# A change to a kernel

A Trainium2 kernel in raw Bass. Each change is traced through the code before it is run; then its result is given, and at the end why.

## The inputs

From the reference program:

~~~python
kernel_name = 'mk_xattn_ffn_d1_seqx_r4_ab06d1'
~~~

The reference program's inputs, by name, type and shape:

~~~text
x: float32 [4, 1024, 256]
ctx_1024: float32 [4, 64, 256]
mask_Bx1xSxS2_ik1: int32 [4, 1, 1024, 64]
L0_xattn_Wq: float32 [256, 256]
L0_xattn_bq: float32 [256]
L0_xattn_Wk: float32 [256, 16]
L0_xattn_bk: float32 [16]
L0_xattn_Wv: float32 [256, 16]
L0_xattn_bv: float32 [16]
L0_xattn_Wo: float32 [256, 256]
L0_xattn_bo: float32 [256]
L0_ffn_mix_kernel: float32 [3, 256]
L0_ffn_W1: float32 [9, 256, 64]
L0_ffn_b1: float32 [9, 64]
L0_ffn_W2: float32 [9, 64, 256]
L0_ffn_b2: float32 [9, 256]
L0_ffn_Wo1: float32 [256, 64]
L0_ffn_bo1: float32 [64]
L0_ffn_Wo2: float32 [64, 9]
L0_ffn_bo2: float32 [9]
L0_ffn_gamma: float32 [256]
L0_ffn_beta: float32 [256]
~~~

## The kernel

This version passes the check below. Parts that the changes do not touch are left out, as marked.

~~~python
from contextlib import ExitStack
import numpy as np
import concourse.bass as bass
from concourse import mybir
F32 = mybir.dt.float32
F32R = mybir.dt.float32r
BF16 = mybir.dt.bfloat16
I32 = mybir.dt.int32
ALU = mybir.AluOpType
ACT = mybir.ActivationFunctionType
AX = mybir.AxisListType
P = 128
B, S, D = 4, 1024, 256
SK = 64
H, DK = 16, 16
NPATH, DM = 9, 64
CH = 512
NJ = S // CH
NT = CH // P
KD = D // P
NPAIR = H // 2
NM = 5
EPS = 1e-5
MASKED = -float(2.0 ** 100)
C_ID = 0
C_IB = C_ID + P
C_D4 = C_IB + P // 2
C_D2 = C_D4 + 4 * SK
C_MI = C_D2 + 2 * SK
C_SM = C_MI + CH // 2
C_E = C_SM + 2 * P // 2
C_VM = C_E + NPAIR * 32
C_IO = C_VM + 32
C_LO = C_IO + NPATH
C_LB = C_LO + 1
C_CST = C_LB + 1
# ... lines 37 to 42 left out
def constants():
# ... lines 44 to 46 left out
    c[:, C_ID:C_ID + P] = np.eye(P)
    c[:, C_IB:C_IB + P // 2] = as_bf16(np.eye(P))
    c[:, C_D4:C_D4 + 4 * SK] = (r % 64) // DK == hk // SK
# ... lines 50 to 61 left out
    c[:, C_LB:C_LB + 1] = np.where(r < DM + NPATH, 0, -1)
    c[:, C_IO:C_IO + NPATH] = np.arange(NPATH) - NPATH
    return c
def layer_program(nc, x, ctx, mask, Wq, bq, Wk, bk, Wv, bv, Wo, bo, mixk, W1, b1, W2, b2,
                  Wo1, bo1, Wo2, bo2, gamma, beta, consts, out):
    with ExitStack() as stack:
        def sb(name, shape, dt=F32):
            return stack.enter_context(nc.sbuf_tensor(name, shape, dt))
# ... lines 70 to 72 left out
        cst = sb("cst", [P, C_CST])
# ... lines 74 to 78 left out
        wo2 = sb("wo2", [P, NPATH])
# ... lines 80 to 86 left out
        bo2s = sb("bo2s", [P, NPATH])
# ... lines 88 to 94 left out
        kst, ksth, kstl = sb("kst", [P, 2 * SK]), sb("ksth", [P, 2 * SK], F32R), sb("kstl", [P, 2 * SK], F32R)
# ... lines 96 to 102 left out
        mT = sb("mT", [P, NJ, CH], BF16)
# ... lines 104 to 109 left out
        qr, ql = sb("qr", [P, KD, CH], F32R), sb("ql", [P, KD, CH], F32R)
        mx = sb("mx", [P, NT, H])
        nm = sb("nm", [P, NT, 4, 2 * H], BF16)
        nmT = sb("nmT", [P, CH], BF16)
# ... lines 114 to 120 left out
        x1 = sb("x1", [P, NJ, NT, D])
        xh2 = sb("xh2", [P, NJ, NT, D])
        x2T = sb("x2T", [P, KD, S + 2])
        xm = sb("xm", [P, KD, CH])
        xmh, xml = sb("xmh", [P, KD, S], F32R), sb("xml", [P, KD, S], F32R)
        edge = sb("edge", [P, KD, 3])
        hs = sb("hs", [P, NM, CH])
        h4s = sb("h4s", [P, CH])
        hmh, hml = sb("hmh", [P, NM, CH], F32R), sb("hml", [P, NM, CH], F32R)
        lhh, lhl = sb("lhh", [P, NM - 1, CH], F32R), sb("lhl", [P, NM - 1 - KD, CH], F32R)
        wq32 = h4s[:, :].rearrange("p (c n) -> p c n", c=KD)
        hs_flat = hs[:, :, :].rearrange("p m t -> p (m t)")
        w1_32 = hs_flat[:, 0:KD * NM * P].rearrange("p (c n) -> p c n", c=KD)
        w2_32 = hs_flat[:, KD * NM * P:KD * NM * P + NM * D].rearrange("p (m n) -> p m n", m=NM)
# ... lines 135 to 141 stand in the diff
        bc32 = y[:, 0, :].rearrange("p (c n) -> p c n", c=KD)
        b2_32 = y[DM:DM + 2 * NPATH, 1, :]
        ps = stack.enter_context(nc.psum_tensor("ps", [P, 8, CH], F32))
        ident = cst[:, C_ID:C_ID + P]
        ident_b = cst[:, C_IB:C_IB + P // 2].bitcast(BF16)
        mask_ident = cst[:, C_MI:C_MI + CH // 2].bitcast(BF16)
        max_rows = cst[:, C_SM:C_SM + 2 * SK].bitcast(BF16)
        def bf16_bank(bank):
            return ps[:, bank, 0:CH // 2].bitcast(BF16)
        s_ident, s_rows, s_cst = sem("identity_loaded"), sem("score_constants_loaded"), sem("other_constants_loaded")
        s_ctx, s_wk, s_wq = sem("context_loaded"), sem("key_value_weights_loaded"), sem("wq_loaded")
        s_bq = sem("bq_loaded")
        s_wo_in, s_wf = sem("wo_loaded"), sem("ffn_weights_loaded")
        s_x = [sem(f"x_loaded{j}") for j in range(NJ)]
# ... lines 156 to 174 left out
        s_sn, s_mx = sem("scores_for_max"), sem("max_taken")
        s_nmh, s_nm = sem("negmax_hi"), sem("negmax_split")
        s_nTp, s_nT = sem("negmaxT_in_psum"), sem("negmaxT_copied")
        s_st, s_e = sem("scoresT_in_psum"), sem("exp_done")
        s_o, s_dn, s_osb = sem("pv_in_psum"), sem("denominators_in_psum"), sem("pv_copied")
# ... lines 180 to 187 left out
        s_f, s_fa, s_fv = sem("ffn_slot_filled"), sem("ffn_slot_read_by_act"), sem("ffn_slot_read_by_dve")
        s_th = sem("tanh_taken")
        s_gsum, s_gmax, s_gcand, s_oh = sem("gate_sum"), sem("gate_max"), sem("gate_cand"), sem("onehot")
        s_x1b, s_yg, s_yo = sem("x1_plus_beta"), sem("times_gamma"), sem("out_ready")
        s_lf, s_lfa, s_lfv = sem("last_ffn_filled"), sem("last_ffn_read_by_act"), sem("last_ffn_read_by_dve")
        s_hb, s_lhb, s_b2h = sem("last_path_hi_below_lo"), sem("last_chunk_last_path_hi_below_lo"), sem("b2_hi")
        s_lhh, s_lhl, s_lones = sem("last_selected_hi"), sem("last_selected_lo"), sem("last_b2_selector_ones")
        s_lyg, s_lx1b, s_lyo = sem("last_times_gamma"), sem("last_x1_plus_beta"), sem("last_out_ready")
        s_tb, s_tn, s_tg, s_ty = sem("tail_bias"), sem("tail_normalised"), sem("tail_times_gamma"), sem("tail_out_ready")
        s_xh2f, s_hh, s_hl = sem("xh2_kept"), sem("selected_hi"), sem("selected_lo")
        s_out = [sem(f"out_stored{j}") for j in range(NJ)]
        def at(b, per_row, n):
            return b * per_row + n
        xr = x.rearrange("b (j k p) d -> p b j k d", p=P, k=NT)
# ... lines 202 to 207 stand in the diff
            return slice(64 * a, 64 * a + 64)
        def banks_for_max(n, f):
            return (6, 2) if n and not f else (2, 4)
        def row_broadcast(vec, n, parts=P):
            return vec.rearrange("(o n) -> o n", o=1).broadcast_to([parts, n])
        HALVES = ((0, 1), (2, 3))
        LAST_GROUPS = ((0, 1), (2,), (3,))
        BEFORE_TAIL = NJ * (B - 1)
        TAIL_LN = (ln3, ln2)
        NFA, NFV, NU = NM, NM + 3, 2 * NM + 3
        class Path:
            def __init__(self, filled, read_by_act, read_by_dve, hi_done, lo_done, hi_below):
                self.s_f, self.s_fa, self.s_fv, self.s_hh, self.s_hl = filled, read_by_act, read_by_dve, hi_done, lo_done
                self.s_hb = hi_below
            def filled(self, b, j, use):
                return self.count(b, j, NU, self.uses.index(use) + 1)
# ... lines 224 to 227 left out
        class Usual(Path):
# ... lines 229 to 234 left out
            def bank(self, j, use):
                return 6 + (j * NU + self.uses.index(use)) % 2
# ... lines 237 to 244 left out
            def hi_below(self):
                return hml[DM:, NM - 1, :]
# ... lines 247 to 251 left out
        class Last(Path):
            uses = ["h4", "h0", "h1", "gate", "h2", "h3", "rep0", "rep1", "rep2", "rep3", "rep4", "w2a", "w2b", "w2c"]
            banks = {"h4": 4, "h0": 0, "h1": 1, "h2": 2, "h3": 3, "gate": 5, "rep0": 0, "rep1": 1, "rep2": 2, "rep3": 3,
# ... lines 255 to 259 left out
            def bank(self, j, use):
                return self.banks[use]
# ... lines 262 to 267 left out
            def lo(self, m, r):
                return qr[0:r, m, :] if m < KD else lhl[0:r, m - KD, :] if m < 4 else xTl[0:r, 0, :]
            def hi_below(self):
                return xTl[DM:, 0, :]
            def x(self, k):
                group = [k in tiles for tiles in self.w2].index(True)
                i = self.w2[group].index(k)
                return ps[:, self.banks[("w2a", "w2b", "w2c")[group]], i * D:(i + 1) * D]
# ... lines 276 to 278 left out
        def rows_of(m):
            return P if m < 4 else DM + 2 * NPATH
        def lo_rows_of(m):
            return P if m < 4 else DM
        block = stack.enter_context(nc.Block())
        @block.sync
        def _(sp):
            def load(dst, src, s):
                sp.dma_start(dst, src).then_inc(s, 16)
            load(cst[:, C_ID:C_D4], consts[:, C_ID:C_D4], s_ident)
            load(xin[:, 0], xr[:, 0, 0], s_x[0])
            load(min_[:, 0], mr[:, 0, 0], s_m[0])
            load(cst[:, C_D4:C_E], consts[:, C_D4:C_E], s_rows)
# ... lines 292 to 302 left out
            def load_ffn_weights():
                for c in range(KD):
                    load(w1_32[:, c, 0:NPATH * DM].rearrange("p (n m) -> p n m", n=NPATH),
                         W1[:, c * P:(c + 1) * P, :].rearrange("n p m -> p n m"), s_wf)
                load(w1_32[:, :, NPATH * DM:], Wo1.rearrange("(c p) m -> p c m", p=P), s_wf)
                load(w2_32[:, 0:4, :], W2[0:8].rearrange("(t a) m d -> (a m) t d", a=2), s_wf)
                load(w2_32[0:DM, 4, :], W2[8], s_wf)
                load(w2_32[DM:, 4, :], W2[8], s_wf)
                for i in range(2):
                    load(y[DM + i * NPATH:DM + (i + 1) * NPATH, 1, :], b2, s_wf)
                load(wo2[DM:, :], Wo2, s_wf)
                load(b1s[:, 0:4], b1[0:8].rearrange("(t a) m -> (a m) t", a=2), s_wf)
                load(b1s[0:DM, 4:5], b1[8].rearrange("(m o) -> m o", o=1), s_wf)
                load(b1s[DM:, 4:5], bo1.rearrange("(m o) -> m o", o=1), s_wf)
                load(bo2s[:, :], row_broadcast(bo2, NPATH), s_wf)
# ... lines 318 to 322 left out
            load(cst[:, C_E:], consts[:, C_E:C_CST], s_cst)
# ... lines 324 to 336 left out
            for half in range(2):
                h = slice(2 * half, 2 * half + 2)
                sp.wait_ge(s_ty, half + 1)
                sp.dma_start(outr[:, B - 1, 0, h], y[:, h, :]).then_inc(s_out[0], 16)
                sp.wait_ge(s_lyo, half + 1)
                sp.dma_start(outr[:, B - 1, 1, h], last_y[:, h, :]).then_inc(s_out[1], 16)
            sp.wait_ge(s_out[0], 16 * (B - 1) + 32)
            sp.wait_ge(s_out[1], 16 + 16 * (B - 1) + 32)
        @block.tensor
        def _(pe):
            def two_pass(out_, lhs, rhs):
                for i in range(2):
                    for k in range(KD):
                        nc.tensor.matmul(out_, lhs[i](k), rhs(k), start=(i == 0 and k == 0), stop=False)
            def third_pass(out_, lhs, rhs):
# ... lines 352 to 357 stand in the diff
                for b in range(B):
                    for k in range(KD):
                        i = (k * B + b) * SK
                        mm = nc.tensor.transpose(ps[:, 3, i:i + SK], ctx_in[:, b, k * P:(k + 1) * P], ident[0:SK, 0:SK])
                mm.then_inc(s_setup_pe, 1)
            def keys():
                pe.wait_ge(s_setup_v, 2)
                pe.wait_ge(s_wk, 16 * WK_LOADS)
                for k in range(KD):
                    mm = nc.tensor.matmul(ps[:, 4, 0:B * SK].rearrange("p (b s) -> p b s", b=B), wk8[:, k, :],
                                          ctxT[:, k, :, 0, :], start=(k == 0), stop=(k == KD - 1))
                mm.then_inc(s_setup_pe, 1)
            def values():
                for b in range(B):
                    for k in range(KD):
                        mm = nc.tensor.matmul(ps[:, 1, b * DK:(b + 1) * DK], ctxT[:, k, b, :, :], wv[:, k, :],
                                              start=(k == 0), stop=(k == KD - 1))
                mm.then_inc(s_setup_pe, 1)
            def mask_transposed(b, j, mask_bank):
                pe.wait_ge(s_mb, at(b, NJ, j + 1))
                if mask_bank == 2:
                    pe.wait_ge(s_mx, at(b, NJ * NT, j * NT))
                else:
                    pe.wait_ge(s_setup_v, 4)
                for k in range(NT):
                    mm = nc.tensor.transpose(bf16_bank(mask_bank)[:, k * P:(k + 1) * P], mb[:, k, :, :], ident_b)
                mm.then_inc(s_mTp, 1)
            def t1(b, j, bank, mask_bank=2):
                first = (b, j) == (0, 0)
                if first:
                    pe.wait_ge(s_ln1d, 1)
# ... lines 389 to 396 stand in the diff
                    if bank == 0:
                        pe.wait_ge(s_x2T, at(b, NJ * KD, (j - 2) * KD + c + 1))
                    for k in range(NT):
                        mm = nc.tensor.transpose(ps[:, bank + c, k * P:(k + 1) * P], xh1[:, k, c * P:(c + 1) * P], ident)
                    mm.then_inc(s_xTp, 1)
                if first:
                    mask_transposed(b, j, mask_bank)
            def wq(b, j, bank, first_f=False):
                pe.wait_ge(s_xTl, at(b, NJ, j + 1))
                if first_f:
                    pe.wait_ge(s_x1, at(b, 2 * NJ, 2 * j - 2))
                elif bank == 0:
                    pe.wait_ge(s_x2T, at(b, NJ * KD, (j - 1) * KD))
# ... lines 410 to 413 left out
            def scores_for_max(b, j, k, banks):
                if k == 0:
                    pe.wait_ge(s_qr, at(b, NJ, j + 1))
                    pe.wait_ge(s_km, at(b, 3, 1))
                    pe.wait_ge(s_mT, at(b, NJ, j + 1))
                if banks[k % 2] == 2 and k < 2:
                    pe.wait_ge(s_rd, at(b, NJ, j))
                if banks[k % 2] == 4 and k < 2:
                    pe.wait_ge(s_oT, at(b, 2 * NJ, 2 * j))
                if banks[k % 2] == 6 and k < 2:
                    pe.wait_ge(s_q, at(b, NJ * KD, (j + 1) * KD))
                if k >= 2:
                    pe.wait_ge(s_mx, at(b, NJ * NT, j * NT + k - 1))
                ks = slice(k * P, (k + 1) * P)
                bank = banks[k % 2]
                for a in range(2):
                    r = half_rows(a)
                    nc.tensor.matmul(ps[:, bank + a, :], mT[r, j, ks], mask_ident[r, :], start=True, stop=False)
                for m in range(KD):
                    for a in range(2):
                        r = half_rows(a)
                        mm = nc.tensor.matmul(ps[:, bank + a, m * 256:(m + 1) * 256], qr[r, m, ks], kmx[r, :],
                                              start=False, stop=(m == KD - 1))
                mm.then_inc(s_sn, 1)
            def negmax_transposed(b, j, bank, n):
                pe.wait_ge(s_nm, at(b, NJ, j + 1))
                if n:
                    pe.wait_ge(s_q, at(b, NJ * KD, (j + 1) * KD))
                for k in range(NT):
                    mm = nc.tensor.transpose(bf16_bank(bank)[:, k * P:(k + 1) * P], nm[:, k, :, :], ident_b)
                mm.then_inc(s_nTp, 1)
            def scores_transposed(b, j, t, front):
                if t == 0:
                    if front:
                        pe.wait_ge(s_mT, at(b, NJ, j + 2))
                    else:
                        pe.wait_ge(s_nT, at(b, NJ, j + 1))
# ... lines 451 to 472 stand in the diff
                if front and f:
                    pe.wait_ge(s_q, at(b, NJ * KD, (j + 2) * KD))
# ... lines 475 to 480 stand in the diff
                                              start=True, stop=True)
                mm.then_inc(s_o, 1)
                for p in range(NPAIR):
                    for k in range(NT):
                        mm = nc.tensor.matmul(ps[32 * k:32 * k + 32, 2, 0:P], cst[:, C_E + 32 * p:C_E + 32 * p + 32],
                                              e[:, p, k * P:(k + 1) * P], start=(p == 0), stop=(p == NPAIR - 1))
                mm.then_inc(s_dn, 1)
            def spread(b, j):
                pe.wait_ge(s_rd, at(b, NJ, j + 1))
                pe.wait_ge(s_osb, at(b, NJ, j + 1))
                for c in range(KD):
                    for k in range(NT):
                        mm = nc.tensor.matmul(ps[:, SPREAD_BANKS[k], c * P:(c + 1) * P], bc[quarter(k), c, :],
                                              rDs[quarter(k), :], start=True, stop=True)
                mm.then_inc(s_bc, 1)
            def project_out(b, j, tiles):
                pe.wait_ge(s_oT, at(b, 2 * NJ, 2 * j + tiles[0] // 2 + 1))
                for k in tiles:
                    for c in range(KD):
                        mm = nc.tensor.matmul(ps[:, k // 2, (k % 2) * D:(k % 2 + 1) * D], osb[:, c, k * P:(k + 1) * P],
                                              wo[:, c, :], start=(c == 0), stop=(c == KD - 1))
                mm.then_inc(s_wo, 1)
            def t2(b, j, bank=0):
# ... lines 504 to 507 left out
                for c in range(KD):
                    for k in range(NT):
                        mm = nc.tensor.transpose(ps[:, bank + c, k * P:(k + 1) * P], xh2[:, j, k, c * P:(c + 1) * P], ident)
                    mm.then_inc(s_x2p, 1)
            def take_slot(b, j, use, L):
                if L is last:
# ... lines 514 to 516 left out
                    elif use[:3] == "rep":
# ... lines 518 to 524 left out
                else:
                    before = j * NU + L.uses.index(use) - 2
# ... lines 527 to 543 left out
            def gate(b, j, L=usual):
                o = take_slot(b, j, "gate", L)
                pe.wait_ge(s_th, at(b, NJ, j + 1))
                for k in range(NT):
                    mm = nc.tensor.matmul(o[:, k * NPATH:(k + 1) * NPATH], thT[DM:, k * P:(k + 1) * P],
                                          wo2[DM:, :], start=True, stop=True)
                mm.then_inc(L.s_f, 1)
            def rep(b, j, m, L=usual):
                o = take_slot(b, j, f"rep{m}", L)
                if m == 0:
                    pe.wait_ge(s_oh, at(b, NJ, j + 1))
                for k in range(NT):
                    ks = slice(k * P, (k + 1) * P)
                    for a in range(2):
                        p = 2 * m + a
                        if p < NPATH:
# ... lines 560 to 566 stand in the diff
                use, i = ("w2a", "w2b", "w2c")[group], L.w2[group].index(k)
                if i == 0 and terms == "hi":
                    take_slot(b, j, use, L)
                o = ps[:, L.bank(j, use), i * D:(i + 1) * D]
                ks = slice(k * P, (k + 1) * P)
                for m in range(NM):
                    r = rows_of(m)
                    if terms == "hi":
                        if k == 0:
                            pe.wait_ge(L.s_hh, L.count(b, j, NM, m + 1))
                        if m < 4:
                            nc.tensor.matmul(o, L.hi(m, r)[:, ks], w2h[:, m, :], start=(m == 0), stop=False)
                        nc.tensor.matmul(o, L.hi(m, r)[:, ks], w2l[0:r, m, :], start=False, stop=False)
                    else:
# ... lines 581 to 584 left out
                        mm = nc.tensor.matmul(o, L.lo(m, P)[:, ks], w2h[:, m, :], start=False, stop=(m == NM - 1))
                if k == L.w2[group][-1] and terms == "lo":
                    mm.then_inc(L.s_f, 1)
            def w2_tiles(b, j, tiles, L=usual):
                for k in tiles:
                    w2_product(b, j, k, "hi", L)
                    w2_product(b, j, k, "lo", L)
            def step(n, front, f, after, late=None):
                banks = banks_for_max(n, f)
                fb = 0 if f else 6
                if n:
                    scores_transposed(*n, 0, front)
                if late:
                    wq(*front, fb, f)
                    t2(*late, 6 if f else 0)
                    scores_transposed(*n, 1, front)
# ... lines 601 to 606 stand in the diff
                    wq(*front, fb)
                if not n:
                    values()
                if f:
                    w1(*f, 1)
                    gate(*f)
                if n:
                    pv(*n, front, f)
                if f:
                    rep(*f, 0)
                    w1(*f, 2)
# ... lines 618 to 623 stand in the diff
                if n:
# ... lines 625 to 634 stand in the diff
                    scores_for_max(*front, 3, banks)
                if not n:
                    wq(*after, fb)
                if n:
# ... lines 639 to 650 stand in the diff
                    w2_product(*f, 2, "hi")
                    w2_product(*f, 0, "lo")
                    w2_tiles(*f, (1,))
                    w2_product(*f, 2, "lo")
# ... lines 655 to 661 stand in the diff
                    t2(*n)
                if f and not front:
                    w2_tiles(*f, (3,))
# ... lines 665 to 670 stand in the diff
            pe.wait_ge(s_wql, 1)
            pe.wait_ge(s_rows, 16)
            step(None, (0, 0), None, (0, 1))
            pe.wait_ge(s_cst, 16)
            pe.wait_ge(s_bcr, 1)
            pe.wait_ge(s_wo_in, 32)
            step((0, 0), (0, 1), None, (1, 0))
            step((0, 1), (1, 0), None, (1, 1), (0, 0))
            for done in (s_w1h, s_w1l, s_w2h, s_w2l):
                pe.wait_ge(done, 1)
            for r in range(1, B - 1):
                step((r, 0), (r, 1), (r - 1, 0), (r + 1, 0), (0, 1) if r == 1 else None)
                step((r, 1), (r + 1, 0), (r - 1, 1), (r + 1, 1))
            step((B - 1, 0), (B - 1, 1), (B - 2, 0), None)
# ... lines 685 to 692 left out
            rep(*f0, 0, behind)
            rep(*f0, 1, behind)
            w1(*f1, 4, last)
            rep(*f0, 2, behind)
            w1(*f1, 0, last)
            rep(*f0, 3, behind)
            w1(*f1, 1, last)
            rep(*f0, 4, behind)
# ... lines 701 to 703 left out
            for m in range(NM):
                rep(*f1, m, last)
# ... lines 706 to 708 left out
        def _(act):
# ... lines 710 to 726 left out
            def mask_copy(b, j, mask_bank):
                act.wait_ge(s_mTp, at(b, NJ, j + 1))
                nc.scalar.activation(mT[:, j, :], bf16_bank(mask_bank), ACT.Copy).then_inc(s_mT, 1)
            def copies_t1(b, j, bank, first=False, mask_bank=2):
                if not first:
                    act.wait_ge(s_st, at(b, NJ * NPAIR, (j - 1) * NPAIR))
                    mask_copy(b, j, mask_bank)
# ... lines 734 to 737 left out
                if first:
                    mask_copy(b, j, mask_bank)
            def q_copy(b, j, bank):
                if (b, j) == (0, 0):
                    act.wait_ge(s_bq, 16)
                act.wait_ge(s_st, at(b, NJ * NPAIR, j * NPAIR))
                for m in range(KD):
                    act.wait_ge(s_qp, at(b, NJ * KD, j * KD + m + 1))
                    nc.scalar.activation(q[:, m, :], ps[:, bank + m, :], ACT.Identity, bias=bqs[:, m:m + 1]).then_inc(s_q, 1)
            def q_round(b, j):
                act.wait_ge(s_q, at(b, NJ * KD, (j + 1) * KD))
                nc.scalar.activation(qr[:, :, :], q[:, :, :], ACT.Copy).then_inc(s_qr, 1)
            def maxima(b, j, bank):
                act.wait_ge(s_nTp, at(b, NJ, j + 1))
                act.wait_ge(s_st, at(b, NJ * NPAIR, j * NPAIR))
                nc.scalar.activation(nmT[:, :], bf16_bank(bank), ACT.Copy).then_inc(s_nT, 1)
            def softmax_exp(b, j, half):
# ... lines 755 to 762 stand in the diff
                nc.scalar.activation(osb[:, :, :], ps[:, 0:2, :], ACT.Copy).then_inc(s_osb, 1)
            def copy_t2(b, j, bank=0):
                act.wait_ge(s_xm, at(b, NJ * KD, 0))
                for c in range(KD):
                    act.wait_ge(s_x2p, at(b, NJ * KD, j * KD + c + 1))
                    nc.scalar.activation(x2T[:, c, 1 + j * CH:1 + (j + 1) * CH], ps[:, bank + c, :], ACT.Copy).then_inc(s_x2T, 1)
            def layernorm1_apply(b, j):
                act.wait_ge(s_xTp, at(b, NJ * KD, j * KD))
                act.wait_ge(s_ln1b, at(b, NJ, j + 1))
                for k in range(NT // 2 if (b, j) == (0, 0) else NT):
                    a = nc.scalar.activation(xh1[:, k, :], xin[:, j, k, :], ACT.Identity,
                                             bias=ln1[5][:, k:k + 1], scale=ln1[7][:, k:k + 1])
                a.then_inc(s_ln1, 1)
            def layernorm2_apply(b, j):
# ... lines 777 to 789 left out
            def hidden(b, j, m, L=usual):
# ... lines 791 to 794 left out
                if m == 4:
# ... lines 796 to 798 left out
                    nc.scalar.activation(thT[DM:, :], ps[DM:, bank, :], ACT.Tanh, bias=b1s[DM:, 4:5]).then_inc(s_th, 1)
                    nc.scalar.activation(L.h(4, slice(0, DM)), ps[0:DM, bank, :], ACT.Identity,
                                         bias=b1s[0:DM, 4:5]).then_inc(L.s_fa, 1)
# ... lines 802 to 806 left out
            def selected_hi(b, j, m, L=usual):
# ... lines 808 to 810 left out
                if m == NM - 1:
                    nc.scalar.activation(L.hi_below(), L.selected(m, DM), ACT.Copy).then_inc(L.s_hb, 1)
            def step(n, front, f, after, late=None):
# ... lines 814 to 841 left out
                    pv_copy(*n)
                if f:
                    hidden(*f, 2)
                    hidden(*f, 3)
                    keep_xh2(*f)
                    for m in range(NM):
                        selected_hi(*f, m)
                if after and not f:
                    layernorm1_apply(*after)
                if late and not f:
                    early_mixed_hi(n[0])
                if not n:
                    copies_t1(*after, 6, False, 1)
# ... lines 855 to 861 stand in the diff
                    copy_t2(*n)
                if after and f:
                    copies_t1(*after, 0)
            act.wait_ge(s_init, 1)
            nc.scalar.activation(tables[:, :], halfneg[:, :], ACT.Exp)
            layernorm1_apply(0, 0)
            wq_high()
            copies_t1(0, 0, 6, True)
            step(None, (0, 0), None, (0, 1))
            step((0, 0), (0, 1), None, (1, 0))
            step((0, 1), (1, 0), None, (1, 1), (0, 0))
            act.wait_ge(s_w1l, 1)
            act.wait_ge(s_w2l, 1)
# ... lines 875 to 896 left out
            hidden(*f1, 2, last)
            hidden(*f1, 3, last)
            for m in range(NM):
                selected_hi(*f1, m, last)
            for i, half in enumerate(HALVES):
                act.wait_ge(s_tb, i + 1)
                for k in half:
                    a = nc.scalar.activation(xh2f[:, k, :], xh2f[:, k, :], ACT.Identity,
                                             bias=ln3[5][:, k:k + 1], scale=ln3[7][:, k:k + 1])
                a.then_inc(s_tn, 1)
        @block.vector
        def _(dve):
            v = nc.vector
            def memsets():
                v.memset(x2T[:, :, 0:1], 0.0).then_inc(s_fv, 1)
                v.memset(x2T[:, :, S + 1:S + 2], 0.0)
            def transposed_context_copied():
                dve.wait_ge(s_setup_pe, 1)
                for a in range(2):
                    ins = v.tensor_copy(ctxT[:, :, :, a, :], ps[:, 3, :].rearrange("p (c b s) -> p c b s", c=KD, b=B))
                ins.then_inc(s_setup_v, 1)
            def key_weights_repeated():
                dve.wait_ge(s_wk, 16 * WK_LOADS)
                v.tensor_copy(wk8[:, :, :].rearrange("p c (h d) -> p c h d", h=8),
                              wk[:, :, :].rearrange("p c (h d) -> p c h d", h=1).broadcast_to([P, KD, 8, DK])).then_inc(s_setup_v, 1)
            def keys():
                dve.wait_ge(s_setup_pe, 2)
                v.tensor_scalar(krep[:, :, :], ps[:, 4, 0:B * SK].rearrange("p (b s) -> p b s", b=B), bks[:, 0:1],
                                float(DK) ** -0.5, ALU.add, ALU.mult).then_inc(s_setup_v, 1)
            def values():
                dve.wait_ge(s_setup_pe, 3)
                v.tensor_tensor(vall[:, :, :], ps[:, 1, 0:B * DK].rearrange("p (b d) -> p b d", b=B),
# ... lines 929 to 944 left out
            def ffn_weights_lo():
# ... lines 946 to 949 left out
                v.tensor_tensor(w2l[0:DM, 4, :], w2_32[0:DM, 4, :], w2h[0:DM, 4, :].bitcast(F32), ALU.subtract)
                b2_parts = w2l[DM:DM + 2 * NPATH, 4, :]
                v.tensor_copy(b2_parts, b2_32).then_inc(s_b2h, 1)
                dve.wait_ge(s_b2h, 1)
                v.scalar_tensor_tensor(out=b2_parts, in0=b2_parts.bitcast(F32), scalar=cst[DM:DM + 2 * NPATH, C_LB:C_LB + 1],
                                       in1=b2_32, op0=ALU.mult, op1=ALU.add).then_inc(s_w2l, 1)
                dve.wait_ge(s_w2l, 1)
                v.memset(hs[DM:, 4, :], 1.0).then_inc(s_ones, 1)
# ... lines 958 to 1007 left out
            def q_round(b, j):
                for m in range(KD):
                    dve.wait_ge(s_q, at(b, NJ * KD, j * KD + m + 1))
                    a = v.tensor_copy(qr[:, m, :], q[:, m, :])
                a.then_inc(s_qr, 1)
            def take_max(b, j, k, banks):
                dve.wait_ge(s_sn, at(b, NJ * NT, j * NT + k + 1))
                bank = banks[k % 2]
                v.tensor_reduce(mx[:, k, :].rearrange("p (a h) -> p a h", a=2),
                                ps[:, bank:bank + 2, :].rearrange("p a (h s) -> p a h s", s=SK),
                                AX.X, ALU.max).then_inc(s_mx, 1)
            def split_max(b, j):
                dve.wait_ge(s_mx, at(b, NJ * NT, (j + 1) * NT))
                maxima = mx[:, :, :].rearrange("p k (r h) -> p k r h", r=1).broadcast_to([P, NT, 4, H])
                v.tensor_copy(nm[:, :, :, 0:H], maxima).then_inc(s_nmh, 1)
                dve.wait_ge(s_nmh, at(b, NJ, j + 1))
                v.tensor_tensor(nm[:, :, :, H:2 * H], maxima, nm[:, :, :, 0:H], ALU.subtract).then_inc(s_nm, 1)
            def invert(b, j):
# ... lines 1026 to 1031 left out
                v.scalar_tensor_tensor(out=rDs[:, :], in0=rDs[:, :].bitcast(F32), scalar=cst[:, C_LO:C_LO + 1], in1=rD[:, :],
                                       op0=ALU.mult, op1=ALU.add).then_inc(s_rd, 1)
            def attn_normalise(b, j):
                dve.wait_ge(s_bc, at(b, NJ, j + 1))
                dve.wait_ge(s_osb, at(b, NJ, j + 1))
                for half in range(2):
                    h, banks = slice(2 * half * P, 2 * (half + 1) * P), slice(SPREAD_BANKS[2 * half], SPREAD_BANKS[2 * half] + 2)
                    o = osb[:, :, h].rearrange("p c (k t) -> p k c t", k=2)
                    v.tensor_tensor(o, o, ps[:, banks, 0:KD * P].rearrange("p k (c t) -> p k c t", c=KD),
                                    ALU.mult).then_inc(s_oT, 1)
            def x1_stats(b, j, half):
                c = at(b, NJ, j + 1)
                h = slice(2 * half, 2 * half + 2)
                dve.wait_ge(s_xb, c)
                dve.wait_ge(s_wo, at(b, 2 * NJ, 2 * j + half + 1))
                v.tensor_tensor(x1[:, j, h, :], ps[:, half, :].rearrange("p (k d) -> p k d", d=D), x1[:, j, h, :],
                                ALU.add).then_inc(s_x1, 1)
                dve.wait_ge(s_x1, at(b, 2 * NJ, 2 * j + half + 1))
                row_stats(lambda k: x1[:, j, k, :], ln2, (2 * half, 2 * half + 1)).then_inc(s_ln2s, 1)
                if half:
# ... lines 1052 to 1090 left out
            def argmax(b, j, L=usual):
# ... lines 1092 to 1094 left out
                scores, found = [ps[:, bank, i * NT * NPATH:(i + 1) * NT * NPATH].rearrange("p (k n) -> p k n", n=NPATH)
                                 for i in range(2)]
                v.tensor_tensor(scores, scores, bo2s[:, :].rearrange("p (k n) -> p k n", k=1).broadcast_to([P, NT, NPATH]),
                                ALU.add).then_inc(s_gsum, 1)
                dve.wait_ge(s_gsum, c)
                v.tensor_reduce(gmax[:, :], scores, AX.X, ALU.max).then_inc(s_gmax, 1)
                dve.wait_ge(s_gmax, c)
                iota = cst[:, C_IO:C_IO + NPATH].rearrange("p (k n) -> p k n", k=1).broadcast_to([P, NT, NPATH])
                def per_tile(t):
                    return t[:, :].rearrange("p (k n) -> p k n", n=1).broadcast_to([P, NT, NPATH])
                v.tensor_tensor(found, scores, per_tile(gmax), ALU.is_ge).then_inc(s_gcand, 1)
                dve.wait_ge(s_gcand, at(b, 2 * NJ, 2 * j + 1))
                v.tensor_tensor(found, found, iota, ALU.mult).then_inc(s_gcand, 1)
                dve.wait_ge(s_gcand, at(b, 2 * NJ, 2 * j + 2))
# ... lines 1109 to 1115 stand in the diff
            def select(b, j, m, L=usual):
                dve.wait_ge(L.s_fa, L.read_by_act(b, j, min(m + 2, NFA)))
                dve.wait_ge(L.s_f, L.filled(b, j, f"rep{m}"))
                r = rows_of(m)
                v.tensor_tensor(L.selected(m, r), L.h(m, slice(0, r)), ps[0:r, L.bank(j, f"rep{m}"), :],
                                ALU.mult).then_inc(L.s_fv, 1)
            def last_selected_lo(b, j, m):
                r = lo_rows_of(m)
                dve.wait_ge(s_lhh, m + 1)
                v.tensor_tensor(last.lo(m, r), last.selected(m, r), last.hi(m, r).bitcast(F32), ALU.subtract).then_inc(s_lhl, 1)
            def residual(b, j, group, L=usual):
                c = at(b, NJ, j + 1)
                if group == 0 and L is not last:
                    dve.wait_ge(s_xh2f, c)
# ... lines 1130 to 1138 left out
            def residual_stats(b, j, half):
                c = at(b, NJ, j + 1)
                residual_row_stats(b, j, half)
                if half:
# ... lines 1143 to 1156 left out
            def step(n, front, f, after, late=None):
                banks = banks_for_max(n, f)
# ... lines 1159 to 1178 left out
                if n:
                    invert(*n)
                if front and not f:
                    take_max(*front, 0, banks)
                    take_max(*front, 1, banks)
                if not n:
                    x_lo(*after, 6)
                if n:
                    attn_normalise(*n)
                if f:
                    select(*f, 1)
                    select(*f, 2)
                    if front:
                        take_max(*front, 0, banks)
# ... lines 1193 to 1204 stand in the diff
                    if front:
                        take_max(*front, 2, banks)
                        take_max(*front, 3, banks)
                        split_max(*front)
                    if n:
                        x1_stats(*n, 0)
                        x1_stats(*n, 1)
                if f and not front:
                    layernorm2_apply(*n)
                if f:
                    residual(*f, 0)
                    residual_stats(*f, 0)
                if f and not front:
                    last_column(n[0])
# ... lines 1219 to 1253 left out
            v.memset(e[DM:, 4, :], 1.0).then_inc(s_lones, 1)
# ... lines 1255 to 1260 left out
            for half in range(2):
                residual(*f0, half, behind)
                residual_row_stats(*f0, half, behind)
                tail_variance(half, half + 1, -1.0)
# ... lines 1265 to 1277 left out
        def _(pool):
# ... lines 1279 to 1284 left out
            def operands(b):
                pool.wait_ge(s_st, at(b, NJ * NPAIR, 0))
                g.tensor_tensor(kmx[:, :].rearrange("p (h s) -> p h s", h=4), krep[:, bass.ds(b, 1), :].broadcast_to([P, 4, SK]),
                                cst[:, C_D4:C_D4 + 4 * SK].rearrange("p (h s) -> p h s", h=4), ALU.mult).then_inc(s_km, 1)
                for keys in (kst, ksth):
                    g.tensor_tensor(keys[:, :].rearrange("p (h s) -> p h s", h=2), krep[:, bass.ds(b, 1), :].broadcast_to([P, 2, SK]),
                                    cst[:, C_D2:C_D2 + 2 * SK].rearrange("p (h s) -> p h s", h=2), ALU.mult).then_inc(s_kr, 1)
                pool.wait_ge(s_kr, 2 * (b + 1))
                g.tensor_tensor(kstl[:, :], kst[:, :], ksth[:, :].bitcast(F32), ALU.subtract).then_inc(s_km, 1)
            def value_operand(b):
# ... lines 1295 to 1297 left out
                g.tensor_tensor(vd[:, :].rearrange("p (h d) -> p h d", h=2), vall[:, bass.ds(b, 1), :].broadcast_to([P, 2, DK]),
                                cst[:, C_VM:C_VM + 32].rearrange("p (h d) -> p h d", h=2), ALU.mult).then_inc(s_km, 1)
# ... lines 1300 to 1312 left out
            def q_lo(b, j):
                pool.wait_ge(s_qr, at(b, NJ, j + 1))
                for c in range(KD):
                    g.tensor_tensor(ql[:, c, :], q[:, c, :], qr[:, c, :].bitcast(F32), ALU.subtract).then_inc(s_ql, 1)
# ... lines 1317 to 1458 left out
def kernel(**inputs):
# ... lines 1460 to 1465 left out
    args = [nc.dram_tensor(f"in_{n}", a.shape, mybir.dt.from_np(a.dtype), kind="ExternalInput").ap()
# ... lines 1467 to 1471 left out
~~~

## The check

Each version is built for the chip and then run in the instruction-level simulator with its race detector on. The run must end, and the outputs must be finite and agree with the reference within bounds. A version can fail by a data race, a semaphore race, a deadlock, NaN or inf, wrong values, a read of memory that it has not written, or a refusal by the build. The simulator fills memory that was never written with NaN and refuses most reads of bytes that still belong to an earlier tile. The race detector takes semaphore waits and drains, with what follows from them, as order. Queue order serves between TensorE's matmuls and transposes, except in the row-tile case below; on another engine it does not order a compute instruction's write after an earlier compute instruction's read, whatever the distance. It also counts as data races, when nothing orders them, two engines on one PSUM bank and 32-partition quadrant, reads included; two matmuls from different row tiles of one tiling mode into one bank and quadrant; and two Pool instructions in which different Q7 cores both read or both write the same 16 partitions, the cores being counted from each operand's start partition. A wait on an engine's compute instruction covers its earlier compute instructions. Most reads of SBUF or PSUM bytes last written under another tensor's name are refused, padding included.

## Change 1, to the kernel above

~~~diff
--- before.py
+++ after.py
@@ -135,7 +135,7 @@
         thT = sb("thT", [P, CH])
         gmax = sb("gmax", [P, NT])
         gidx = sb("gidx", [P, NT])
-        oh = sb("oh", [P, NT, 2 * NPATH], BF16)
+        oh = sb("oh", [P, NT, DM], BF16)
         x1b = sb("x1b", [P, NJ, NT, D])
         xh2f = sb("xh2f", [P, NT, D])
         y = sb("y", [P, NT, D])
@@ -202,6 +202,8 @@
         outr = out.rearrange("b (j k p) d -> p b j k d", p=P, k=NT)
         mr = mask.rearrange("b o (j k p) s -> p (b o) j k s", p=P, k=NT)
         SPREAD_BANKS = (0, 1, 4, 5)
+        PAIR_ORDER = (0, 2, 1, 3)
+        SCORE_BANK = [2 + PAIR_ORDER.index(g) for g in range(4)]
         def quarter(g):
             return slice(32 * g, 32 * g + 32)
         def half_rows(a):
@@ -352,6 +354,9 @@
                 for k in range(KD):
                     mm = nc.tensor.matmul(out_, lhs(k), rhs(k), start=False, stop=(k == KD - 1))
                 return mm
+            def keep_busy(bank, n, moving):
+                for _ in range(n):
+                    nc.tensor.matmul(ps[:, bank, 0:moving.shape[-1]], ident_b, moving, start=True, stop=True)
             def context_transposed():
                 pe.wait_ge(s_ident, 16)
                 pe.wait_ge(s_ctx, 16)
@@ -389,8 +394,6 @@
                 else:
                     mask_transposed(b, j, mask_bank)
                 pe.wait_ge(s_ln1, at(b, NJ, j + 1))
-                if mask_bank == 2:
-                    pe.wait_ge(s_nT, at(b, NJ, j))
                 pe.wait_ge(s_q, at(b, NJ * KD, j * KD))
                 pe.wait_ge(s_qr, at(b, NJ, j))
                 for c in range(KD):
@@ -451,22 +454,23 @@
                     pe.wait_ge(s_q, at(b, NJ * KD, (j + 1) * KD))
                     pe.wait_ge(s_km, at(b, 3, 2))
                     pe.wait_ge(s_mx, at(b, NJ * NT, (j + 1) * NT))
+                for g in PAIR_ORDER:
+                    if t and g < 2:
+                        pe.wait_ge(s_e, at(b, NJ * 4, j * 4 + g + 1))
+                    nc.tensor.matmul(ps[:, SCORE_BANK[g], :], ksth[quarter(g), :], qr[quarter(g), t, :], start=True, stop=False)
                 for g in range(4):
-                    if t and g % 2 == 0:
-                        pe.wait_ge(s_e, at(b, NJ * 4, j * 4 + g // 2 + 1))
-                    nc.tensor.matmul(ps[:, 2 + g, :], ksth[quarter(g), :], qr[quarter(g), t, :], start=True, stop=False)
-                for g in range(4):
-                    nc.tensor.matmul(ps[:, 2 + g, :], kstl[quarter(g), :], qr[quarter(g), t, :], start=False, stop=False)
+                    nc.tensor.matmul(ps[:, SCORE_BANK[g], :], kstl[quarter(g), :], qr[quarter(g), t, :], start=False, stop=False)
                 pe.wait_ge(s_ql, at(b, NJ * KD, j * KD + t + 1))
                 for g in range(4):
-                    nc.tensor.matmul(ps[:, 2 + g, :], ksth[quarter(g), :], ql[quarter(g), t, :], start=False, stop=False)
-                for g in (0, 2, 1, 3):
-                    r = half_rows(g // 2)
-                    nc.tensor.matmul(ps[:, 2 + g, :], mask_ident[r, 0:P], mT[r, j, :], start=False, stop=False)
+                    nc.tensor.matmul(ps[:, SCORE_BANK[g], :], ksth[quarter(g), :], ql[quarter(g), t, :], start=False, stop=False)
                 if t == 0:
                     pe.wait_ge(s_nT, at(b, NJ, j + 1))
                 for g in range(4):
-                    nc.tensor.matmul(ps[:, 2 + g, :], max_rows[quarter(g), t * P:(t + 1) * P], nmT[quarter(g), :],
+                    nc.tensor.matmul(ps[:, SCORE_BANK[g], :], max_rows[quarter(g), t * P:(t + 1) * P], nmT[quarter(g), :],
+                                     start=False, stop=False)
+                for g in PAIR_ORDER:
+                    r = half_rows(g // 2)
+                    nc.tensor.matmul(ps[:, SCORE_BANK[g], :], mask_ident[r, 0:P], mT[r, j, :],
                                      start=False, stop=True).then_inc(s_st, 1)
             def pv(b, j, front, f):
                 pe.wait_ge(s_km, at(b, 3, 3))
@@ -475,6 +479,8 @@
                 else:
                     pe.wait_ge(s_x2T, at(b, NJ * KD, j * KD))
                 for half in range(2):
+                    if half and not f:
+                        keep_busy(1, 5, mask_ident)
                     pe.wait_ge(s_e, at(b, NJ * 4, j * 4 + 2 * half + 2))
                     for p in range(4):
                         mm = nc.tensor.matmul(ps[32 * p:32 * p + 32, half, :], vd[:, :], e[:, 4 * half + p, :],
@@ -560,7 +566,7 @@
                             sel = oh[:, k, p:p + 1].broadcast_to([P, DM])
                             mm = nc.tensor.matmul(o[a * DM:(a + 1) * DM, ks], sel, ident_b, start=True, stop=True)
                         else:
-                            mm = nc.tensor.matmul(o[DM:DM + 2 * NPATH, ks], oh[:, k, :], ident_b, start=True, stop=True)
+                            mm = nc.tensor.matmul(o[DM:, ks], oh[:, k, :], ident_b, start=True, stop=True)
                 mm.then_inc(L.s_f, 1)
             def w2_product(b, j, k, terms, L=usual):
                 group = [k in tiles for tiles in L.w2].index(True)
@@ -601,6 +607,8 @@
                 if f:
                     w1(*f, 0)
                     w1(*f, 4)
+                if n == (0, 0):
+                    keep_busy(1, 6, mask_ident)
                 if n and not late:
                     scores_transposed(*n, 1, front)
                 if front and not late and n != (0, 0):
@@ -618,6 +626,9 @@
                     w1(*f, 3)
                 elif front:
                     scores_for_max(*front, 0, banks)
+                    if n:
+                        pe.wait_ge(s_osb, at(n[0], NJ, n[1] + 1))
+                        keep_busy(0, 5, mask_ident)
                     scores_for_max(*front, 1, banks)
                 if not n:
                     t1(*after, 6, 1)
@@ -625,10 +636,9 @@
                     spread(*n)
                 if f:
                     rep(*f, 1)
+                    rep(*f, 2)
                     if front:
                         scores_for_max(*front, 0, banks)
-                    rep(*f, 2)
-                    if front:
                         scores_for_max(*front, 1, banks)
                 elif front:
                     scores_for_max(*front, 2, banks)
@@ -639,12 +649,11 @@
                     project_out(*n, (0, 1))
                 if f:
                     rep(*f, 3)
-                    if front:
-                        scores_for_max(*front, 2, banks)
                     rep(*f, 4)
                 if n:
                     project_out(*n, (2, 3))
                 if f and front:
+                    scores_for_max(*front, 2, banks)
                     scores_for_max(*front, 3, banks)
                 if f:
                     w2_product(*f, 0, "hi")
@@ -655,7 +664,7 @@
                 if f and front:
                     w2_tiles(*f, (3,))
                 if front:
-                    negmax_transposed(*front, 3 if f else 6 if n else 0, n)
+                    negmax_transposed(*front, 3 if n else 0, n)
                 if after and n and not f:
                     t1(*after, 6)
                 if f:
@@ -665,6 +674,7 @@
                 if after and f:
                     t1(*after, 0)
             context_transposed()
+            keep_busy(1, 13, cst[:, C_ID:C_D4].bitcast(BF16))
             t1(0, 0, 6)
             keys()
             pe.wait_ge(s_wqh, 1)
@@ -755,8 +765,9 @@
                 act.wait_ge(s_dn, at(b, NJ, j))
                 for i in (2 * half, 2 * half + 1):
                     act.wait_ge(s_st, at(b, NJ * NPAIR, j * NPAIR + 2 * i + 2))
-                    bank = 2 + 2 * (i % 2)
-                    nc.scalar.activation(e[:, 2 * i:2 * i + 2, :], ps[:, bank:bank + 2, :], ACT.Exp).then_inc(s_e, 1)
+                    g = i % 2
+                    nc.scalar.activation(e[:, 4 * half + g:4 * half + g + 3:2, :], ps[:, 2 + 2 * g:4 + 2 * g, :],
+                                         ACT.Exp).then_inc(s_e, 1)
             def pv_copy(b, j):
                 act.wait_ge(s_o, at(b, NJ, j + 1))
                 act.wait_ge(s_wo, at(b, 2 * NJ, 2 * j))
@@ -855,7 +866,7 @@
                 if f:
                     layernorm2_apply(*n)
                 if front:
-                    maxima(*front, 3 if f else 6 if n else 0)
+                    maxima(*front, 3 if n else 0)
                 if after and n and not f:
                     copies_t1(*after, 6)
                 if f:
@@ -1109,7 +1120,7 @@
                 v.tensor_reduce(gidx[:, :], found, AX.X, ALU.min).then_inc(L.s_fv, 1)
                 dve.wait_ge(L.s_fv, L.read_by_dve(b, j, 1))
                 twice = [P, NT, 2, NPATH]
-                v.tensor_tensor(oh[:, :, :].rearrange("p k (a n) -> p k a n", a=2),
+                v.tensor_tensor(oh[:, :, 0:2 * NPATH].rearrange("p k (a n) -> p k a n", a=2),
                                 cst[:, C_IO:C_IO + NPATH].rearrange("p (k a n) -> p k a n", k=1, a=1).broadcast_to(twice),
                                 gidx[:, :].rearrange("p (k a n) -> p k a n", a=1, n=1).broadcast_to(twice),
                                 ALU.is_equal).then_inc(s_oh, 1)
@@ -1193,12 +1204,11 @@
                         take_max(*front, 1, banks)
                     select(*f, 3)
                     select(*f, 4)
-                    if front:
-                        take_max(*front, 2, banks)
                     if n:
                         x1_stats(*n, 0)
                         x1_stats(*n, 1)
                     if front:
+                        take_max(*front, 2, banks)
                         take_max(*front, 3, banks)
                         split_max(*front)
                 else:
~~~

### Trace

1. Hunks in order, no judgement.
   - `oh` grows from `[P, NT, 18]` to `[P, NT, 64]` BF16.
   - `PAIR_ORDER` gives `SCORE_BANK = [2, 4, 3, 5]`.
   - `keep_busy` adds filler matmuls with `ident_b` stationary.
   - `t1` loses the wait on `s_nT`.
   - `scores_transposed` gets new banks and `s_e` waits, and the mask matmuls move last.
   - `pv` gains filler on bank 1.
   - `rep` for p = 9 writes `o[DM:, ks]`, 64 rows, from `oh[:, k, :]`.
   - `step` gains filler on banks 1 and 0, with a wait on `s_osb`; `rep` 2 and `scores_for_max` 2 move.
   - `negmax_transposed` and `maxima` use bank 3 whenever `n` is set.
   - Filler of 13 matmuls at the start.
   - `softmax_exp` writes strided `e` slots.
   - `argmax` writes `oh[:, :, 0:2 * NPATH]`.
   - DVE's `take_max` 2 moves after `x1_stats`.

2. Score banks. The g order is 0, 2, 1, 3, into banks 2, 3, 4, 5. At t = 1, g = 0 waits for `s_e` at 4j+1, the exp over banks 2 and 3; g = 1 waits for 4j+2, the exp over banks 4 and 5. Both pairs are released before being overwritten. Each bank still has one first matmul with `start=True`.

3. Exp. Is the data put in the right `e` slot? For half = 0, i = 0, `s_st` at 2 means g 0 and 2 are final, because the closing mask matmuls run in `PAIR_ORDER`. The output slice is `0:3:2`, slots 0 and 2, from banks 2 and 3. For i = 1 it is `1:4:2`, slots 1 and 3, from banks 4 and 5. For half = 1 the slices are `4:7:2` and `5:8:2`. All eight slots are covered once and `pv` still reads `e[:, 4 * half + p, :]`.

4. Row tiles. `quarter(g)` matmuls of one t go to four different banks. The 64-row mask matmuls use half 0 in banks 2 and 4, half 1 in banks 3 and 5. `scores_for_max` uses half a in bank+a, which has the same parity. No two row tiles of one mode meet in one bank inside the function, and reuse from `spread` in banks 4 and 5 lies behind DVE reads.

5. Negated maxima in bank 3. Is bank 3 overwritten while ACT reads it? The PE write follows `pe.wait_ge(s_nm, ...)`, so all four `take_max` reads are over. The next writer is `scores_transposed` g = 2 at t = 0. Without `front` it waits for `s_nT` first. With `front` it waits for `s_mT` at j+2; ACT issues `maxima(*front, ...)` before `copies_t1(*after, ...)` whenever `n` is set, and a wait on that copy covers the earlier ACT instruction. For the first step `n` is None, the mask copy comes before `maxima`, but the bank is 0; `pv` writes bank 0 only after PE's later `s_nT` wait.

6. The wait removed from `t1` protected bank 6 from the old negmax copy. Nothing of negmax is left there; `take_max` reads of banks 6 and 7 are covered by the `s_nm` wait. `mask_transposed` uses bank 2, with its `s_mx` wait. This removal is sound.

7. Filler operands. `cst[:, C_ID:C_D4]` is 192 fp32 words, 384 bf16 columns, loaded under `s_ident`, waited in `context_transposed`; float identity words seen as bf16 are 1.0 and 0, finite. `mask_ident` is 512 columns, under `s_rows`, waited before the first step. Each output fits one bank.

8. Filler on bank 1 in step (0,0). Earlier readers are DVE `values` and ACT's `mask_copy` for (0,1). The mask transposes waited for `s_setup_v` at 4, and `scores_transposed((0,0), 0, front)` waits for `s_mT` at 2, so both reads are done. In `pv((0,1))`, `s_x2T` at 2 covers both copies of t2(0,0) out of banks 0 and 1.

9. Filler on bank 0 after `scores_for_max(*front, 0, banks)`: the wait `s_osb` at n[1]+1 covers `pv_copy`, which needs `s_o`, already issued by PE, and `s_wo` of earlier work. No cycle appears in the printed lines; part of ACT's step is left out.

10. Reordering with f. PE: rep1, rep2, scores 0 and 1, rep3, rep4, project (2,3), scores 2 and 3. DVE: select 1, 2, max 0, 1, select 3, 4, `x1_stats` 0 and 1, max 2, 3. rep3's slot needs select 1 and rep4's needs select 2, both ahead. `x1_stats` 1 needs project (2,3), which precedes scores 2. Orders agree.

11. `oh`. Who writes columns 18 to 63? The only printed writer is `argmax`:
   `v.tensor_tensor(oh[:, :, 0:2 * NPATH].rearrange(...), ... ALU.is_equal).then_inc(s_oh, 1)`, covering 18 of 64. The diff adds no memset of `oh`. `memsets()` touches only `x2T`; the printed later memsets touch `hs` and `e`. Unchanged lines left out could only reach the new columns through a whole-tile write, for which the old 18-column tensor had no use, since `argmax` filled it.

12. The reader: for m = 4, a = 1, p = 9, k = 0, `nc.tensor.matmul(o[DM:, ks], oh[:, k, :], ident_b, start=True, stop=True)` takes all 64 columns as stationary. Columns 18 to 63 of each k are 46 × 2 = 92 bytes per partition never written, filled with NaN. It happens at the first `rep(*f, 4)`, f = (0,0), in step ((1,0), (1,1), (0,0), ...).

13. Does the NaN matter? It lands in PSUM partitions 82 to 127. `select` reads `ps[0:r]` with r = 64 + 18 = 82, so those rows are not consumed, and later users of the slot start with `start=True`. Output values would probably survive. The check, however, fails on a read of memory the kernel has not written, and the matmul operand is such a read.

14. Other legality of this matmul: output partitions 64 to 127, 64 stationary columns, 128 moving columns, both bf16. The start at 64 equals its width, so placement is fine. The slot's quadrant 3 has no concurrent reader, since `take_slot` frees the whole bank.

15. Weighing. Banks, waits and reorderings close. The one remaining fault is certain on every schedule: the p = 9 matmul reads 46 columns of `oh` per tile which no printed instruction writes. A NaN seen in PSUM would be the same event under another name. The forecast is a refusal for an uninitialised read at the first rep4; the remaining doubt is a write in lines left out or a tolerated unused NaN.

Verdict before the run: it reads memory that it has not written, or goes out of bounds (chance of passing: 10 in 100).

### Result

The version read memory that it had not written, or went out of bounds.

~~~text
RuntimeError: Attempt to read data for sbuf tensor oh (id: 94) accessed memory that's partially uninitialized
~~~

## Trying a fix

Steps 11 and 12 found it: the message's `oh` is the stationary of the p = 9 matmul, partly uninitialised in columns 18 to 63. A repair can write those columns once before the first `s_oh`; `memsets()` does so and keeps the 64-column stationary.

~~~diff
--- before.py
+++ after.py
@@ -922,4 +922,5 @@
                 v.memset(x2T[:, :, 0:1], 0.0).then_inc(s_fv, 1)
                 v.memset(x2T[:, :, S + 1:S + 2], 0.0)
+                v.memset(oh[:, :, 2 * NPATH:], 0.0)
             def transposed_context_copied():
                 dve.wait_ge(s_setup_pe, 1)
~~~

The memset and `argmax` write disjoint columns that together fill all 64, and PE's wait on `s_oh` in `rep` covers DVE's earlier memset, so no new semaphore is needed. The zeros reach only PSUM rows 82 to 127, which `select` never reads. The place of the `memsets()` call is left out, likely early on DVE. The larger risk is a race or an ordering fault in the moved score matmuls or fillers that the refused read hid. Chance of passing: 85 in 100.

The patched version passed the check.

The patched version passed the check; it was not run on a chip. The patch cures the fault for the check: columns 18 to 63 now hold zeros, and the 64-column stationary and the rest of the change stay. It adds one small DVE instruction and no wait. The place of the `memsets()` call was a guess at left-out lines, which the pass bears out. Narrowing the operand to `oh[:, k, 0:2 * NPATH]`, with its output rows, would be another place to mend, but takes back the wide read.

## Why change 1 failed

The deciding rule is the stated check: no matmul operand may read memory that the kernel has not written, whether or not the result is used. Before the change `oh` had `2 * NPATH` columns and `argmax` wrote all of them, so the whole-row read in `rep` was covered.

By the code a chip's results would be unharmed: the extra columns reach only PSUM rows that `select` leaves out with `ps[0:r]`. This is not run.

On a chip. Only the checker objects to this; by the code and the pages no harm to the result on a chip follows (not run).

The trace in hindsight. Steps 11 and 12 decided it, and both hold.

Step 11 rested partly on left-out lines, where a write of the whole of `oh` might have stood; the message settles that none covered it in time. Step 15's doubt, whether unused NaN columns might be tolerated, is settled too: the simulator refuses the read itself. Step 14's "`take_slot` frees the whole bank" and step 9's "No cycle appears in the printed lines" lean on left-out lines. The patched version's pass agrees with both, as far as the simulator goes.

To carry over. When a tile is widened so that an operand can be read at full width, count the columns its writers fill against the columns every reader takes, even where the extra results are never used.
